# A change to a kernel

A Trainium2 kernel in raw Bass. Each change is traced through the code before it is run; then its result is given, and at the end why.

## The inputs

From the reference program:

~~~python
kernel_name = 'mk_flamingo_gated_d2_seqx_r8_370c61'
~~~

The reference program's inputs, by name, type and shape:

~~~text
x: float32 [64, 64, 128]
ctx_1024: float32 [64, 64, 128]
g_xattn: float32 [2]
g_ffn: float32 [2]
L0_xattn_wq_w: float32 [128, 128]
L0_xattn_wq_b: float32 [128]
L0_xattn_wk_w: float32 [128, 128]
L0_xattn_wk_b: float32 [128]
L0_xattn_wv_w: float32 [128, 128]
L0_xattn_wv_b: float32 [128]
L0_xattn_wo_w: float32 [128, 128]
L0_xattn_wo_b: float32 [128]
L0_ffn_Wg: float32 [128, 8]
L0_ffn_W1: float32 [8, 128, 256]
L0_ffn_W2: float32 [8, 128, 256]
L0_ffn_W3: float32 [8, 256, 128]
L1_xattn_w_sim: float32 [384]
L1_xattn_b_sim: float32 [1]
L1_xattn_W_qv: float32 [512, 128]
L1_xattn_b_qv: float32 [128]
L1_ffn_Wg: float32 [8, 128]
L1_ffn_bg: float32 [8]
L1_ffn_W1: float32 [8, 64, 128]
L1_ffn_W2: float32 [8, 128, 64]
~~~

## The kernel

This version passes the check below. Parts that the changes do not touch are left out, as marked.

~~~python
from contextlib import ExitStack
import numpy as np
import concourse.bass as bass
from concourse import mybir
F32 = mybir.dt.float32
BF16 = mybir.dt.bfloat16
F32R = mybir.dt.float32r
U32 = mybir.dt.uint32
ACT = mybir.ActivationFunctionType
ALU = mybir.AluOpType
AX = mybir.AxisListType.X
P = 128
D = 128
L = 64
NH = 16
DH = D // NH
NG = 4
HG = NH // NG
# ... lines 19 to 22 left out
TOKENS = 64 * L
# ... lines 24 to 28 left out
PACK = 10
# ... lines 30 to 37 left out
CH = TOKENS // P
UA = CH // 2
UH = UA // HALVES
UT = UH + 3
U4 = CH // 4
# ... lines 43 to 50 stand in the diff
    0, 128, 132, 134, 142, 144, 272, 288, 352, 354, 356, 358)
C_N = C_BD + 2 * NB
R_BO, R_BQV, R_BG = 0, 128, 256
R_N = 264
def constants():
# ... lines 56 to 58 left out
    c[p, C_KM + (p % 32) // DH] = 1
# ... lines 60 to 70 left out
    half = PACK // 2
# ... lines 72 to 74 left out
    far = np.zeros((2, P + 4 * P), np.float32)
# ... lines 76 to 81 left out
def flamingo(nc, x, ctx_tok, ctx_t, wq, wk, wv, wo, cols, rows, gates, consts, far,
             f0_wg, f0_w12, f0_w3, wqv, f1_wg, f1_w1, f1_w2, out):
    with ExitStack() as stack:
        def sb(name, shape, dt=F32):
            return stack.enter_context(nc.sbuf_tensor(name, shape, dt))
        def sem(name):
            return stack.enter_context(nc.semaphore(name))
        xs = sb("xs", [P, CH, D])
        ln = sb("ln", [P, CH, 2])
        cst = sb("cst", [P, C_N])
        colv = sb("colv", [P, 6])
        rowv = sb("rowv", [P, R_N])
        rsum = sb("rsum", [P, 2, D])
        rpart = sb("rpart", [P, 3, 2, D], BF16)
        rbias = sb("rbias", [P, 2, D], BF16)
        gate = sb("gate", [P, 5])
        tg = sb("tg", [P, 4])
        bvb = sb("bvb", [P, P])
        farf = sb("farf", [2, 5 * P])
        farb = sb("farb", [2, 5 * P], BF16)
        half = sb("half", [P, 4])
        stat = sb("stat", [P, 2, 4, 6])
        mv = sb("mv", [P, 2, 4, 2])
        ve = sb("ve", [P, 2, 4])
        wq_s, wk_s, wv_s, wo_s = (sb(n, [P, D]) for n in ("wq_s", "wk_s", "wv_s", "wo_s"))
        wv_eo = sb("wv_eo", [P, 2, D])
        bqs = sb("bqs", [P, 1])
        bkm = sb("bkm", [P, HG])
        xn = sb("xn", [P, 2, 4, D])
        cT = sb("cT", [P, 2, 4 * P])
        xT = sb("xT", [P, 2, 4 * P])
        QK = sb("QK", [P, U4, 4 * P])
        QT = QK[:, 0:U4 // 2, :].rearrange("p u (a t) -> p (u a) t", t=2 * P).rearrange("p (s g) t -> p s g t", s=2)
        Kb = QK[:, U4 // 2:U4, :].rearrange("p u (a t) -> p (u a) t", t=2 * P).rearrange("p (s g) t -> p s g t", s=2)
# ... lines 116 to 123 left out
        f0g_s = sb("f0g_s", [P, E])
# ... lines 125 to 209 left out
        def xc(u):
            return (xT[:, 0, :], xT[:, 1, :], PT[:, 2, :], PT[:, 3, :])[u % UG]
# ... lines 212 to 215 left out
        ident = cst[:, C_ID:C_ID + P]
        iota = cst[:, C_IO:C_IO + E]
        bank = [stack.enter_context(nc.psum_tensor(f"bank{i}", [P, 512], F32)) for i in range(8)]
# ... lines 219 to 226 stand in the diff
        zeroed = sem("zeroed")
# ... lines 228 to 235 stand in the diff
                names[name] = sem(name)
            return names[name]
        START_AT_ONE = {
# ... lines 239 to 245 stand in the diff
                eng.sem_inc(S(name), 1)
        block = stack.enter_context(nc.Block())
        x_v = x.rearrange("(t p) c -> p t c", p=P)
        out_v = out.rearrange("(t p) c -> p t c", p=P)
        ctx_v = ctx_tok.rearrange("(t p) c -> p t c", p=P)
# ... lines 251 to 257 stand in the diff
            with eng.Fori(0, turns) as i:
                for s in range(2):
                    body(i * 2 + (first + s), s, ahead)
            for u in range(first + 2 * turns, units):
# ... lines 262 to 267 stand in the diff
            with eng.Fori(0, (behind - loop) // 2) as i:
                for k in range(2):
                    it(i * 2 + (loop + k), (loop + k) % 2)
            for u in range(behind, end):
                it(u, u % 2)
        def wait(eng, semaphore, value):
            if not isinstance(value, int) or value > 0:
                eng.wait_ge(semaphore, value)
        def blocks(eng, step, first, last):
            with eng.Fori(0, last - first) as i:
                for q in range(TURN):
# ... lines 279 to 295 stand in the diff
            sp.dma_start(f1g_s[:], f1_wg).then_inc(ld_f1, 16)
            sp.dma_start(f1w1_s[:], f1_w1).then_inc(ld_f1, 16)
            sp.dma_start(f1w2_s[:], f1_w2).then_inc(ld_f1, 16)
            def half_sent(h):
                sp.wait_ge(zeroed, 16 * E * HALVES)
                sp.wait_ge(S("tails"), 16 * E * (h + 1))
                sp.wait_ge(S("table"), h + 1)
                for i in range(2):
                    sp.wait_ge(sent_s[i], 32 * UH * (h + 1))
            def first_of(t):
                return sp.value_load(table[0:1, 1, t:t + 1], min_val=0, max_val=HALVES * ROWS - P)
            def b_load(t, r):
                sp.dma_start(xb[:, t % 4, :], sent[bass.ds(r, P), :]).then_inc(ld_b[t % 4], 16)
            def c_tokens(u):
                sp.wait_ge(S("a_s"), NG * UA)
                sp.dma_start(QK[:, u, :].rearrange("p (c d) -> p c d", d=D), ctx_v[:, 4 * u:4 * u + 4, :]).then_inc(ld_cC, 16)
            def c_columns(u):
                sp.wait_ge(S("a_pt"), NG * UA)
                sp.dma_start(ctxT[:, u, :], ctx_t[:, 4 * P * u:4 * P * (u + 1)]).then_inc(ld_cC, 16)
            for u in range(UA - 2):
                sp.wait_ge(S("a_v"), u + 1)
                sp.dma_start(cT[:, u % 2, 0:2 * P], ctx_t[:, 2 * P * (u + 2):2 * P * (u + 3)]).then_inc(ld_cT[u % 2], 16)
                if u == 1:
                    sp.wait_ge(fill, 11)
                    for h in range(HALVES):
                        for e in range(E):
                            r = h * ROWS + E * REGION + P * e
                            sp.dma_start(sent[r:r + P, :], zero[:]).then_inc(zeroed, 16)
# ... lines 324 to 327 left out
            for t in range(4, NB):
# ... lines 329 to 331 left out
                sp.wait_ge(S("b_xt"), t - 3)
# ... lines 333 to 335 left out
                if 10 <= t < 10 + 4 * U4 and t % 4 == 2:
                    c_columns((t - 10) // 4)
                if 10 <= t < 10 + 4 * U4 and t % 4 == 0:
                    c_tokens((t - 10) // 4)
            with sp.Fori(0, U4, 1) as u:
                sp.wait_ge(S("d_x"), 1 + u * 4 + 4)
                sp.dma_start(out_v[:, bass.ds(u * 4, 4), :], xs[:, bass.ds(u * 4, 4), :]).then_inc(S("stored"), 16)
            sp.wait_ge(S("stored"), 16 * U4)
        @block.gpsimd
        def _(pool):
            start_at_one(pool, "gpsimd")
            for c, value in enumerate((EPS, 1.0, -0.5, float(np.e))):
                nc.gpsimd.memset(half[:, c:c + 1], value).then_inc(fill, 1)
            nc.gpsimd.memset(rbias[:], 0.0).then_inc(fill, 1)
            nc.gpsimd.memset(wv_eo[:], 0.0).then_inc(fill, 1)
            nc.gpsimd.memset(zero[:], 0.0).then_inc(fill, 1)
            nc.gpsimd.memset(onb[:], 1.0).then_inc(fill, 1)
# ... lines 353 to 359 stand in the diff
                h = k % 2
                nc.gpsimd.tensor_tensor(ve[:, h, 0:n], mv[:, h, 0:n, 1], half[:, 0:1].to_broadcast([P, n]), ALU.add).then_inc(S(f"ve{k // 3}"), 1)
                pool.wait_ge(S(f"ve{k // 3}"), stats_units[k] + u + 1)
                nc.gpsimd.tensor_copy(ln[:, bass.ds(u * n, n), 0], mv[:, h, 0:n, 0])
                nc.gpsimd.tensor_tensor(ln[:, bass.ds(u * n, n), 1], ve[:, h, 0:n], half[:, 2:3].to_broadcast([P, n]), ALU.pow).then_inc(S(f"ln{k}"), 1)
            def second_weight(k, u, n):
                pool.wait_ge(S("dif"), gated[k] + u + 1)
                nc.gpsimd.tensor_tensor(pe2[:, 0:n], half[:, 3:4].to_broadcast([P, n]), dif[:, 0:n], ALU.pow).then_inc(S("second"), 1)
            def send(u, s, behind=None):
                wait_alone(pool, S("r_row"), u + 1)
                rows = xr_end if isinstance(u, int) and u == UA - 1 else xr[:, s]
                for k in range(2):
                    for c in range(2):
                        if behind:
                            pool.wait_ge(S("b_xt"), behind[2 * k + c])
                        nc.gpsimd.indirect_dma_start(sent, bass.IndirectOffsetOnAxis(ap=rowu[:, s, 2 * k + c:2 * k + c + 1], axis=0),
                                                     rows[:, c, :], None).then_inc(sent_s[s], 16)
            def fetch(u, columns, *behind):
# ... lines 378 to 383 left out
                for i, j in enumerate(columns):
                    if u < UG:
                        pool.wait_ge(S("b_xt"), NBH + 5 + 35 * (8 * u + j) // 32)
                    else:
# ... lines 388 to 394 stand in the diff
                pool.wait_ge(S("w12_h"), e + 1)
                nc.gpsimd.tensor_tensor(f0w12_l[:, bass.ds(e, 1), :], f0w12_s[:, bass.ds(e, 1), :], f0w12_h[:, bass.ds(e, 1), :],
                                        ALU.subtract).then_inc(S("w12_l"), 1)
# ... lines 398 to 408 left out
            with pool.Fori(0, E // 2) as i:
# ... lines 410 to 440 left out
            def low_part(u):
                pool.wait_ge(S("d_xhs"), u + 1)
                nc.gpsimd.tensor_tensor(xTl[:, u % 2, :], xT[:, u % 2, :], xTh[:, u % 2, :], ALU.subtract).then_inc(S("d_xls"), 1)
# ... lines 444 to 478 left out
            for u in range(UG, U4):
                low_part(u)
                second_weight(3, u, 4)
                if u < U4 - 2:
                    rstd(3, u + 2, 4)
# ... lines 484 to 506 stand in the diff
            def a_pts(u, g):
                a.wait_ge(S("a_pt"), u * 4 + (g + 1))
                if g == 0:
                    a.wait_ge(S("a_pv"), 1 + u)
                nc.scalar.activation(PT[:, g, :], bank[6 + g % 2][:], ACT.Copy).then_inc(S("a_pts"), 1)
# ... lines 512 to 519 stand in the diff
            def it_a(u, s):
                if not isinstance(u, int):
                    a.wait_ge(ld_f0, 32)
                    nc.scalar.activation(f0w12_h[:, bass.ds(u - 3, 1), :], f0w12_s[:, bass.ds(u - 3, 1), :], ACT.Copy).then_inc(S("w12_h"), 1)
                if has(u):
                    a_pts(u, 0)
# ... lines 526 to 532 stand in the diff
                if has(u):
                    a_pts(u, 2)
                    a_pts(u, 3)
# ... lines 536 to 542 stand in the diff
                    a_exp(u + 1, 1 - s, 3)
            pipelined(a, it_a, -3, 3, UT, UA)
# ... lines 545 to 563 left out
            def c_xts(u):
                a.wait_ge(S("c_xt"), u + 1)
                wait(a, S("c_y"), u - 3)
                nc.scalar.activation(xc(u), bank[5][:], ACT.Copy).then_inc(S("c_xts"), 1)
            def c_e3(u):
                a.wait_ge(S("c_xt"), u + 1)
                nc.scalar.activation(e3[:], bank[5][:], ACT.Identity, bias=colv[:, W2S:W2S + 1],
                                     scale=colv[:, W3S:W3S + 1]).then_inc(S("c_e3"), 1)
            def c_exp(u, s):
                a.wait_ge(S("c_nmx"), u + 1)
                for k in range(4):
                    last = nc.scalar.activation(Pc[:, s, k, :], bank[S_BANK[u // UG]][:, P * k:P * (k + 1)], ACT.Exp,
                                                bias=nmx[:, k:k + 1], accum_out=sm[:, s, k:k + 1])
# ... lines 577 to 591 left out
            def d_xts(u):
                a.wait_ge(S("d_xt"), u + 1)
                nc.scalar.activation(xT[:, u % 2, :], bank[5][:], ACT.Copy).then_inc(S("d_xts"), 1)
# ... lines 595 to 614 left out
            for t in range(NB + 3):
# ... lines 616 to 624 left out
                if t == 8:
                    a.wait_ge(ld_f1, 48)
# ... lines 627 to 641 left out
            def d_gelu(u, k):
                a.wait_ge(S("d_h"), u * 4 + (k + 1))
                wait(a, S("d_hgg"), u * 4 + k)
                nc.scalar.activation(hg[:, k % 2, :], bank[(S_BANK[u // UG], 2)[k % 2]][:], ACT.Gelu).then_inc(S("d_gelu"), 1)
            def d_hts(u, k):
                a.wait_ge(S("d_ht"), 1 + u * 4 + (k + 1))
                wait(a, S("d_y"), u * 4 + k)
# ... lines 649 to 678 left out
        def _(v):
            start_at_one(v, "vector")
            def sums(k, u, n):
                wait_alone(v, S(f"mv{k}"), 1 + u * n)
                if k:
                    wait_alone(v, S(WRITTEN[k]), 1 + (u + 1) * WRITES[k])
                for c in range(n):
                    nc.vector.bn_stats(stat[:, k % 2, c, :], xs[:, u * n + c, :]).then_inc(S(f"bn{k // 3}"), 1)
            def moments(k, u, n):
                wait_alone(v, S(f"ln{k}"), 1 + u)
                wait_alone(v, S(f"bn{k // 3}"), CH * (k % 3) + u * n + n)
                for c in range(n):
                    nc.vector.bn_aggr(mv[:, k % 2, c, :], stat[:, k % 2, c, :]).then_inc(S(f"mv{k}"), 1)
# ... lines 692 to 694 left out
            def norm(u, n, dst, signal, k=0):
                if k:
                    v.wait_ge(S(f"ln{k}"), 2 + u)
                for c in range(n):
                    last = nc.vector.tensor_scalar(dst[:, c, :], xs[:, u * n + c, :], ln[:, u * n + c, 0:1],
                                                   ln[:, u * n + c, 1:2], ALU.subtract, ALU.mult)
                last.then_inc(S(signal), 1)
# ... lines 702 to 718 stand in the diff
                                             cst[:, C_VM:C_VM + 2].unsqueeze(1).unsqueeze(1).to_broadcast([P, 4, NH // 2, 2]))
            last.then_inc(prep, 1)
# ... lines 721 to 727 stand in the diff
            nc.vector.tensor_scalar(rowv[:, R_BO:R_BO + D], rowv[:, R_BO:R_BO + D], tg[:, 0:1], None, ALU.mult).then_inc(prep, 1)
            for e in range(2):
                last = nc.vector.tensor_copy(wv_eo[:, e, :].rearrange("p (h e d) -> p h e d", e=2, d=DH)[:, :, e, :],
                                             wv_s[:].rearrange("p (h e d) -> p h e d", e=2, d=DH)[:, :, e, :])
# ... lines 732 to 746 stand in the diff
            def a_vs(u, s):
                v.wait_ge(S("a_v"), u + 1)
# ... lines 749 to 755 left out
            def a_sub(u, s, g):
                v.wait_ge(S("a_max"), u * 4 + (g + 1))
                nc.vector.tensor_tensor(Pr[:, s, g, :].rearrange("p (m k) -> p m k", k=L), scores(g),
                                        mx[:, g, :].unsqueeze(2).to_broadcast([P, 8, L]), ALU.subtract).then_inc(S("a_sub"), 1)
# ... lines 760 to 762 left out
            def a_nrm(u):
                v.wait_ge(S("a_rec"), u + 1)
                o = bank[5][:, 0:NH * 18].rearrange("p (m c) -> p m c", c=18)
                nc.vector.tensor_tensor(att[:].rearrange("p (m e d) -> p m e d", e=2, d=DH),
                                        o[:, :, 0:16].rearrange("p m (e d) -> p m e d", e=2),
                                        rec[:].unsqueeze(3).to_broadcast([P, NH, 2, DH]), ALU.mult).then_inc(S("a_nrm"), 1)
            def a_x(u):
                v.wait_ge(S("a_y"), u + 1)
                xu = xs[:, bass.ds(u * 2, 2), :] if not isinstance(u, int) else xs[:, 2 * u:2 * u + 2, :]
                nc.vector.tensor_tensor(xu, bank[2][:, 2 * P:4 * P].rearrange("p (c d) -> p c d", d=D), xu, ALU.add).then_inc(S("a_x"), 1)
            def logits(k, u, n, scores):
                v.wait_ge(S("lgp"), gated[k] + u + 1)
                if k == 3:
                    nc.vector.tensor_tensor(lg[:, 0:n, :], scores, rowv[:, R_BG:R_BG + E].unsqueeze(1).to_broadcast([P, n, E]),
                                            ALU.add).then_inc(S("lgs"), 1)
# ... lines 778 to 783 left out
            def experts(k, u, n):
                v.wait_ge(S("top"), gated[k] * 2 + u * n + n)
                nc.vector.tensor_tensor(dif[:, 0:n], top[:, 0:n, 1], top[:, 0:n, 0], ALU.subtract).then_inc(S("dif"), 1)
# ... lines 787 to 791 left out
            def one_hot(k, u, n):
                v.wait_ge(S("idf"), gated[k] + u + 1)
                for h in range(2):
                    nc.vector.tensor_tensor(oh[:, h, 0:n, :], iota.unsqueeze(1).to_broadcast([P, n, E]),
                                            idf[:, 0:n, h:h + 1].to_broadcast([P, n, E]), ALU.is_equal).then_inc(S("oh"), 1)
            def denominator(k, u, n):
                v.wait_ge(S("second"), gated[k] + u + 1)
                nc.vector.tensor_scalar(den[:, 0:n], pe2[:, 0:n], 1.0, None, ALU.add).then_inc(S("den"), 1)
# ... lines 800 to 802 left out
            def first_weight(k, u, n, g, factor, w1):
                v.wait_ge(S("den"), gated[k] * 2 + u * 2 + 2)
                nc.vector.tensor_scalar(w1, den[:, 0:n], tg[:, g:g + 1], factor, ALU.mult, ALU.mult).then_inc(S("w"), 1)
            def second_weight(k, u, n, w1, w2):
                v.wait_ge(S("w"), gated[k] * 2 + u * 2 + 1)
                nc.vector.tensor_tensor(w2, w1, pe2[:, 0:n], ALU.mult).then_inc(S("w"), 1)
# ... lines 809 to 812 left out
            def r_mask(w):
                v.wait_ge(S("oh"), w * 2 + 2)
                nc.vector.tensor_tensor(chosen[:], oh[:, 0, 0:2, :], oh[:, 1, 0:2, :], ALU.add).then_inc(S("r_m"), 1)
            def r_pos(w):
# ... lines 817 to 820 left out
                nc.vector.tensor_tensor(pos[:], bank[3][:, RK:RK + 2 * E].rearrange("p (c e) -> p c e", e=E),
                                        run[:].unsqueeze(1).to_broadcast([P, 2, E]), ALU.add).then_inc(S("r_pos"), 1)
            def r_own(w):
                v.wait_ge(S("r_pos"), w + 1)
                nc.vector.tensor_tensor(ohp[:], oh[:, :, 0:2, :], pos[:].unsqueeze(1).to_broadcast([P, 2, 2, E]), ALU.mult).then_inc(S("r_ohp"), 1)
# ... lines 826 to 841 left out
            def t_count(h):
# ... lines 843 to 846 left out
                if h == 0:
                    v.wait_ge(S("tail"), 1)
                    nc.vector.tensor_copy(run[:], cst[:, C_RG + E:C_RG + 2 * E]).then_inc(S("r_new"), 1)
# ... lines 850 to 877 left out
            def t_first(h):
# ... lines 879 to 883 left out
                nc.vector.scalar_tensor_tensor(first_row[:, h:h + 1], ej[:], float(REGION), cn[:], ALU.mult, ALU.add).then_inc(S("t_col"), 1)
# ... lines 885 to 902 left out
            def back_shift(h):
                stepped()
                then(nc.vector.tensor_tensor(eqd[:], eqd[:], shift[:, h, :].unsqueeze(1).to_broadcast([P, 4 * UH, E]), ALU.mult))
            def back_row(h):
                stepped()
                then(nc.vector.tensor_reduce(bkf[:], eqd[:], AX, ALU.add))
                stepped()
                nc.vector.tensor_tensor(half_of(back, h), half_of(kept_row, h), bkf[:], ALU.add).then_inc(S("back"), 1)
            def kept_weight(w, k):
                return kept_w[:, bass.ds(w, 1), 2 * k:2 * k + 2].rearrange("p a c -> p (a c)")
            def it_a(u, s):
                if isinstance(u, int) and u == UT:
                    t_count(0)
                if isinstance(u, int) and u == UT + 1:
                    t_read(0)
                if has(u - 3):
                    r_pos(u - 3)
                    denominator(1, u - 3, 2)
                    r_own(u - 3)
# ... lines 922 to 934 stand in the diff
                if has(u - 2):
                    r_ln(u - 2, s)
# ... lines 937 to 940 left out
                if isinstance(u, int) and u == UT:
# ... lines 942 to 944 left out
                if isinstance(u, int) and u == UT:
# ... lines 946 to 948 left out
                if isinstance(u, int) and u == UT:
# ... lines 950 to 964 left out
                if isinstance(u, int) and u == UT:
# ... lines 966 to 977 left out
                    experts(1, u - 2, 2)
                if has(u - 1):
# ... lines 980 to 985 stand in the diff
                    r_mask(u - 2)
# ... lines 987 to 993 stand in the diff
                    v.wait_ge(S("b_xts"), t + 1)
                    nc.vector.tensor_tensor(xbl[:, k, :], bank[4][:, 0:P], xbh[:, k, :], ALU.subtract).then_inc(S("b_xls"), 1)
                if first >= 1 and last >= -1:
# ... lines 997 to 999 left out
                    nc.vector.tensor_tensor(act[:, 1 - k, :], sil[:, 1 - k, :], bank[1 - k][:, HID:2 * HID], ALU.mult).then_inc(S("b_act"), 1)
# ... lines 1001 to 1038 left out
            def c_nmx(u):
                v.wait_ge(S("c_rmx"), u + 1)
                nc.vector.tensor_scalar(nmx[:], rmx[:], -1.0, None, ALU.mult).then_inc(S("c_nmx"), 1)
                nc.vector.tensor_scalar(mcol[:], rmx[:], gate[:, 4:5], None, ALU.add).then_inc(S("c_mcol"), 1)
# ... lines 1043 to 1047 left out
            def c_bsub(u):
                v.wait_ge(S("c_bm"), u + 1)
                nc.vector.tensor_tensor(brow[:], maxima(u), bm[:].unsqueeze(2).to_broadcast([4, 2, L]), ALU.subtract).then_inc(S("c_bsub"), 1)
            def c_bs(u):
                v.wait_ge(S("c_bexp"), u + 1)
                nc.vector.tensor_reduce(bs[:], brow[:], AX, ALU.add).then_inc(S("c_bs"), 1)
# ... lines 1054 to 1056 left out
            def c_wrow(u):
                v.wait_ge(S("c_bs"), u * 2 + 2)
                nc.vector.tensor_tensor(wrow[:].rearrange("p (b l) -> p b l", l=L), brow[:],
                                        br[:].unsqueeze(2).to_broadcast([4, 2, L]), ALU.mult).then_inc(S("c_wrow"), 1)
            def c_wbd(u):
                v.wait_ge(S("c_wt"), u + 1)
                nc.vector.tensor_tensor(wbd[:], bank[OWN_BANK[u // UG]][:, 4:8].unsqueeze(2).to_broadcast([P, 4, 2]),
                                        cst[:, C_BI:C_BI + 2].unsqueeze(1).to_broadcast([P, 4, 2]), ALU.mult).then_inc(S("c_wbd"), 1)
# ... lines 1065 to 1067 left out
            def c_ehc(u, s):
                v.wait_ge(S("c_hcs"), u + 1)
                nc.vector.tensor_tensor(ehc[:, s, :].rearrange("p (b l) -> p b l", l=L),
                                        xc(u).rearrange("p (b l) -> p b l", l=L),
                                        hc[:].unsqueeze(2).to_broadcast([P, 8, L]), ALU.mult).then_inc(S("c_ehc"), 1)
# ... lines 1073 to 1335 left out
            for end in (UG, U4):
# ... lines 1337 to 1340 left out
                norm(first + 1, 4, xn[:, 1], "d_ln", 3)
# ... lines 1342 to 1350 left out
                    it_d(u, end)
        @block.tensor
# ... lines 1353 to 1360 stand in the diff
                last.then_inc(S(done), 1)
# ... lines 1362 to 1370 stand in the diff
                for b in range(4):
                    for e in range(2):
                        last = mm(bank[5][L * e:L * (e + 1), P * b:P * (b + 1)], cT[:, s, L * b:L * (b + 1)],
                                  wv_eo[:, e, :], start=True, stop=True)
                last.then_inc(S("a_v"), 1)
# ... lines 1376 to 1386 stand in the diff
                        t = P * p + L * b
                        last = mm(bank[g % 2][L * b:L * (b + 1), 256 * p:256 * (p + 1)], QT[:, s, g, t:t + L],
                                  Kb[:, s, :, t:t + L], start=True, stop=True)
                last.then_inc(S("a_s"), 1)
            def a_pt(u, s, g):
                pe.wait_ge(S("a_exp"), u * 4 + (g + 1))
                wait(pe, S("a_pts"), u * 4 + g)
                transposes("a_pt", bank[6 + g % 2], lambda c: Pr[:, s, g, P * c:P * (c + 1)], 4)
            def a_pv(u, s, g):
# ... lines 1396 to 1398 left out
                for p in range(2):
                    for h in range(2):
                        for b in range(2):
                            m = (p * 8 + 2 * g + h) * 18
                            c = P * (2 * p + h) + L * b
                            last = mm(bank[5][L * b:L * (b + 1), m:m + 18], PT[:, g, c:c + L],
# ... lines 1405 to 1420 left out
            def r_x(w, s):
                pe.wait_ge(S("r_ln"), w + 1)
                pe.wait_ge(S("r_run"), w + 1)
                rows = xr_end if isinstance(w, int) and w == UA - 1 else xr[:, s]
                transposes("r_xt", bank[3], lambda c: rows[:, c, :], 2)
            def r_lg(w):
                pe.wait_ge(S("r_xts"), w + 1)
                for c in range(2):
                    last = mm(bank[3][:, 2 * P + E * c:2 * P + E * (c + 1)], xT[:, 1, P * c:P * (c + 1)], f0g_s[:], start=True, stop=True)
                last.then_inc(S("lgp"), 1)
            def r_rank(w):
                pe.wait_ge(S("r_m"), w + 1)
                of = [bank[3][:, RK + E * c:RK + E * (c + 1)] for c in range(3)]
                mm(of[0], upb[:], chosen[:, 0, :], start=True, stop=True)
                mm(of[1], onb[:], chosen[:, 0, :], start=True, stop=False)
                mm(of[1], upb[:], chosen[:, 1, :], start=False, stop=True)
                mm(of[2], onb[:], chosen[:, 0, :], start=True, stop=False)
                mm(of[2], onb[:], chosen[:, 1, :], start=False, stop=True).then_inc(S("r_rank"), 1)
            def t_row(h):
                n = NW if h == 0 else NB - NW
                pe.wait_ge(S("t_col"), h + 1)
                mm(bank[3][0:1, TB:TB + NBH], first_row[:, h:h + 1], cst[:, C_ID + h * NBH:C_ID + (h + 1) * NBH], start=True, stop=True)
                for k in range(2):
# ... lines 1444 to 1457 stand in the diff
                    a_v(u, s)
                if has(u + 1):
# ... lines 1460 to 1466 stand in the diff
                if has(u - 2):
                    r_x(u - 2, s)
                if has(u):
# ... lines 1470 to 1477 stand in the diff
                    a_y(u - 1)
                if has(u - 2):
                    r_lg(u - 2)
                if has(u + 1):
                    a_s(u + 1, 1 - s, 3)
                if has(u):
                    a_pv(u, s, 0)
                    a_pv(u, s, 1)
                    a_pv(u, s, 2)
                    a_pv(u, s, 3)
                if isinstance(u, int) and u == UT:
                    pe.wait_ge(S("lgs"), u - 1)
                    t_row(0)
            pipelined(pe, it_a, -3, 3, UT, UA)
            pe.wait_ge(S("table"), 1)
            pe.wait_ge(ld_f0, 32)
# ... lines 1494 to 1505 left out
            def b_step(t):
# ... lines 1507 to 1513 left out
                if first >= 1 and last >= -1:
# ... lines 1515 to 1519 left out
                    mm(bank[1 - k][:], xbl[:, 1 - k, :], high, start=False, stop=True).then_inc(S("b_hg"), 1)
# ... lines 1521 to 1731 left out
def kernel(**inputs):
# ... lines 1733 to 1735 left out
    consts, far = constants()
# ... lines 1737 to 1766 left out
~~~

## The check

Each version is built for the chip and then run in the instruction-level simulator with its race detector on. The run must end, and the outputs must be finite and agree with the reference within bounds. A version can fail by a data race, a semaphore race, a deadlock, NaN or inf, wrong values, a read of memory that it has not written, or a refusal by the build. The simulator fills memory that was never written with NaN and refuses most reads of bytes that still belong to an earlier tile. The race detector takes semaphore waits and drains, with what follows from them, as order. Queue order serves between TensorE's matmuls and transposes, except in the row-tile case below; on another engine it does not order a compute instruction's write after an earlier compute instruction's read, whatever the distance. It also counts as data races, when nothing orders them, two engines on one PSUM bank and 32-partition quadrant, reads included; two matmuls from different row tiles of one tiling mode into one bank and quadrant; and two Pool instructions in which different Q7 cores both read or both write the same 16 partitions, the cores being counted from each operand's start partition. A wait on an engine's compute instruction covers its earlier compute instructions. Most reads of SBUF or PSUM bytes last written under another tensor's name are refused, padding included.

## Change 1, to the kernel above

~~~diff
--- before.py
+++ after.py
@@ -43,8 +43,8 @@
 UG = U4 // HALVES
 S_BANK, OWN_BANK = (7, 3), (3, 7)
 LG_FIRST = 2
-X_FIRST = (0, 4, 12, 20, CH)
-stats_units = {0: 0, 1: U4, 2: U4 + UA, 3: 0}
+X_FIRST = (0, 2, 4, 12, CH)
+stats_units = {0: 1, 1: U4 + 1, 2: U4 + UA + 1, 3: 0}
 gated = {1: 0, 3: UA}
 BQ, BK, BV, W1S, W2S, W3S = range(6)
 C_ID, C_KM, C_VM, C_IO, C_BI, C_UP, C_RG, C_TR, C_P, C_RW, C_MK, C_BD = (
@@ -219,8 +219,8 @@
         sent = nc.dram_tensor("sent", (HALVES * ROWS, D), F32, kind="Internal").ap()
         done = [nc.dram_tensor(f"done{h}", (NBH * P, D), F32, kind="Internal").ap() for h in range(HALVES)]
         ld_x = [sem(f"ld_x{i}") for i in range(4)]
-        ld_small, ld_attn, ld_f0g, ld_f0, ld_c, ld_f1 = (
-            sem(n) for n in ("ld_small", "ld_attn", "ld_f0g", "ld_f0", "ld_c", "ld_f1"))
+        ld_first, ld_small, ld_attn, ld_f0, ld_c, ld_f1 = (
+            sem(n) for n in ("ld_first", "ld_small", "ld_attn", "ld_f0", "ld_c", "ld_f1"))
         ld_cT = [sem(f"ld_cT{i}") for i in range(2)]
         ld_cC = sem("ld_cC")
         sent_s = [sem(f"sent{i}") for i in range(2)]
@@ -228,8 +228,7 @@
         ld_b = [sem(f"ld_b{i}") for i in range(4)]
         st_b = [sem(f"st_b{i}") for i in range(4)]
         back_s = [sem(f"back{i}") for i in range(3)]
-        fill, prep, prep_pe, prep_act, prep_b0 = (
-            sem(n) for n in ("fill", "prep", "prep_pe", "prep_act", "prep_b0"))
+        fill, prep, prep_pe, prep_act = (sem(n) for n in ("fill", "prep", "prep_pe", "prep_act"))
         names = {}
         def S(name):
             if name not in names:
@@ -239,7 +238,7 @@
             "vector": ("a_x", "a_nrm", "c_x", "c_sum", "d_hgg", "d_x", "mv0", "mv1", "mv2", "mv3"),
             "scalar": ("a_pts", "d_gelu", "d_hts"),
             "tensor": ("a_pv", "d_ht", "d_y"),
-            "gpsimd": ("ln0", "ln1", "ln2", "ln3"),
+            "gpsimd": ("ln1", "ln2", "ln3"),
         }
         def start_at_one(eng, which):
             for name in START_AT_ONE[which]:
@@ -251,7 +250,7 @@
         def wait_alone(eng, semaphore, value):
             if not isinstance(value, int):
                 eng.compute_val(value)
-            eng.wait_ge(ld_small, 80)
+            eng.wait_ge(ld_small, 64)
             eng.wait_ge(semaphore, value)
         def skewed(eng, units, first, ahead, body):
             turns = (units - first - ahead) // 2
@@ -262,6 +261,8 @@
                 body(u, (u - first) % 2, units - 1 - u)
         def has(u, units=UA):
             return not isinstance(u, int) or 0 <= u < units
+        def begun(u):
+            return isinstance(u, int) and u <= -2
         def pipelined(eng, it, first, loop, behind, end):
             for u in range(first, loop):
                 it(u, u % 2)
@@ -279,17 +280,22 @@
                     step(i * TURN + (TURN * first + q), q, TURN, 4)
         @block.sync
         def _(sp):
-            sp.dma_start(xs[:, 0:4, :], x_v[:, 0:4, :]).then_inc(ld_x[0], 16)
-            sp.dma_start(cst[:], consts).then_inc(ld_small, 16)
-            sp.dma_start(colv[:], cols).then_inc(ld_small, 16)
-            sp.dma_start(rowv[:], rows.partition_broadcast(P)).then_inc(ld_small, 16)
-            sp.dma_start(gate[:], gates.partition_broadcast(P)).then_inc(ld_small, 16)
-            sp.dma_start(farf[:], far).then_inc(ld_small, 16)
-            for s in range(2):
-                sp.dma_start(cT[:, s, 0:2 * P], ctx_t[:, 2 * P * s:2 * P * (s + 1)]).then_inc(ld_cT[s], 16)
-            for i in range(1, 4):
+            def x_load(i):
                 some = slice(X_FIRST[i], X_FIRST[i + 1])
                 sp.dma_start(xs[:, some, :], x_v[:, some, :]).then_inc(ld_x[i], 16)
+            def first_columns(s):
+                sp.dma_start(cT[:, s, 0:2 * P], ctx_t[:, 2 * P * s:2 * P * (s + 1)]).then_inc(ld_cT[s], 16)
+            x_load(0)
+            sp.dma_start(cst[:], consts).then_inc(ld_first, 16)
+            first_columns(0)
+            x_load(1)
+            first_columns(1)
+            sp.dma_start(gate[:], gates.partition_broadcast(P)).then_inc(ld_small, 16)
+            x_load(2)
+            sp.dma_start(rowv[:], rows.partition_broadcast(P)).then_inc(ld_small, 16)
+            sp.dma_start(farf[:], far).then_inc(ld_small, 16)
+            sp.dma_start(f0g_s[:], f0_wg).then_inc(ld_small, 16)
+            x_load(3)
             sp.dma_start(f0w12_s[:], f0_w12).then_inc(ld_f0, 16)
             sp.dma_start(f0w3_s[:], f0_w3).then_inc(ld_f0, 16)
             sp.dma_start(wqv_s[:], wqv).then_inc(ld_c, 16)
@@ -353,7 +359,6 @@
             nc.gpsimd.memset(chosen[:], 0.0).then_inc(fill, 1)
             nc.gpsimd.memset(QK[:, 0:U4 // 2, :], 0.0).then_inc(fill, 1)
             nc.gpsimd.memset(w1c[:], 0.0).then_inc(fill, 1)
-            pool.dma_start(f0g_s[:], f0_wg).then_inc(ld_f0g, 16)
             pool.wait_ge(fill, 11)
             def rstd(k, u, n):
                 pool.wait_ge(S(f"mv{k}"), 1 + u * n + n)
@@ -388,7 +393,13 @@
                         pool.wait_ge(S(behind[i][0]), behind[i][1])
                     nc.gpsimd.indirect_dma_start(yg[:, s, j, :], None, done[u // (U4 // HALVES)],
                                                  bass.IndirectOffsetOnAxis(ap=gidx[:, s, j:j + 1], axis=0)).then_inc(back_s[s], 16)
-            with pool.Fori(0, U4) as u:
+            for i in range(2):
+                two = slice(2 * i, 2 * i + 2)
+                pool.wait_ge(S("mv0"), 1 + 2 * i + 2)
+                nc.gpsimd.tensor_tensor(ve[:, 0, two], mv[:, 0, two, 1], half[:, 0:1].to_broadcast([P, 2]), ALU.add).then_inc(S("ve0"), 1)
+                pool.wait_ge(S("ve0"), i + 1)
+                nc.gpsimd.tensor_tensor(ln[:, two, 1], ve[:, 0, two], half[:, 2:3].to_broadcast([P, 2]), ALU.pow).then_inc(S("ln0"), 1)
+            with pool.Fori(1, U4) as u:
                 rstd(0, u, 4)
             rstd(1, 0, 2)
             def w12_low(e):
@@ -484,23 +495,36 @@
         @block.scalar
         def _(a):
             start_at_one(a, "scalar")
-            for w_s, w in ((wq_s, wq), (wk_s, wk), (wv_s, wv), (wo_s, wo)):
-                a.dma_start(w_s[:], w).then_inc(ld_attn, 16)
-            a.wait_ge(ld_small, 80)
-            nc.scalar.activation(tg[:], gate[:, 0:4], ACT.Tanh).then_inc(prep_act, 1)
+            a.dma_start(colv[:], cols).then_inc(ld_first, 16)
+            for w_s, w, signal in ((wk_s, wk, ld_first), (wq_s, wq, ld_first), (wv_s, wv, ld_attn), (wo_s, wo, ld_attn)):
+                a.dma_start(w_s[:], w).then_inc(signal, 16)
+            a.wait_ge(ld_first, 64)
             nc.scalar.activation(bqs[:], colv[:, BQ:BQ + 1], ACT.Copy, scale=float(DH) ** -0.5).then_inc(prep_act, 1)
             def a_xts(u):
                 a.wait_ge(S("a_xt"), u + 1)
                 nc.scalar.activation(xT[:, 0, 0:2 * P], bank[4][:, 0:2 * P], ACT.Copy).then_inc(S("a_xts"), 1)
+            def a_qs(s, g):
+                rows_g = slice(32 * g, 32 * (g + 1))
+                return nc.scalar.activation(QT[rows_g, s, g, :], bank[4][rows_g, 0:2 * P], ACT.Identity, bias=bqs[rows_g], scale=float(DH) ** -0.5)
+            def a_ks(s, keys):
+                for j in range(HG):
+                    last = nc.scalar.activation(Kb[:, s, j, :], keys, ACT.Identity,
+                                                bias=bkm[:, j:j + 1], scale=cst[:, C_KM + j:C_KM + j + 1])
+                return last
             def a_qks(u, s):
                 a.wait_ge(S("a_qk"), u + 1)
                 for g in range(NG):
-                    rows_g = slice(32 * g, 32 * (g + 1))
-                    nc.scalar.activation(QT[rows_g, s, g, :], bank[4][rows_g, 0:2 * P], ACT.Identity, bias=bqs[rows_g], scale=float(DH) ** -0.5)
-                for j in range(HG):
-                    last = nc.scalar.activation(Kb[:, s, j, :], bank[4][:, 2 * P:4 * P], ACT.Identity,
-                                                bias=bkm[:, j:j + 1], scale=cst[:, C_KM + j:C_KM + j + 1])
-                last.then_inc(S("a_qks"), 1)
+                    a_qs(s, g)
+                a_ks(s, bank[4][:, 2 * P:4 * P]).then_inc(S("a_qks"), 1)
+            def first_keys():
+                a.wait_ge(prep_pe, 1)
+                a.wait_ge(prep, 1)
+                a_ks(0, bank[7][:, 0:2 * P])
+            def first_queries():
+                a.wait_ge(S("a_qk"), 1)
+                a.wait_ge(fill, 11)
+                for g in range(NG):
+                    a_qs(0, g).then_inc(prep_act, 1)
             def a_exp(u, s, g):
                 a.wait_ge(S("a_sub"), u * 4 + (g + 1))
                 nc.scalar.activation(Pr[:, s, g, :], Pr[:, s, g, :], ACT.Exp).then_inc(S("a_exp"), 1)
@@ -512,8 +536,11 @@
             def a_ats(u):
                 a.wait_ge(S("a_at"), u + 1)
                 nc.scalar.activation(attT[:], bank[2][:, 0:2 * P], ACT.Copy).then_inc(S("a_ats"), 1)
-            a.wait_ge(prep, 3)
-            a.wait_ge(fill, 11)
+            first_keys()
+            a_xts(0)
+            first_queries()
+            a.wait_ge(ld_small, 64)
+            nc.scalar.activation(tg[:], gate[:, 0:4], ACT.Tanh).then_inc(prep_act, 1)
             def r_xts(v):
                 a.wait_ge(S("r_xt"), v + 1)
                 nc.scalar.activation(xT[:, 1, 0:2 * P], bank[3][:, 0:2 * P], ACT.Copy).then_inc(S("r_xts"), 1)
@@ -526,7 +553,7 @@
                     a_pts(u, 1)
                 if has(u - 1):
                     a_ats(u - 1)
-                if has(u + 2):
+                if has(u + 2) and not begun(u):
                     a_xts(u + 2)
                 if has(u - 2):
                     r_xts(u - 2)
@@ -536,7 +563,7 @@
                 if has(u + 1):
                     a_exp(u + 1, 1 - s, 0)
                     a_exp(u + 1, 1 - s, 1)
-                if has(u + 2):
+                if has(u + 2) and not begun(u):
                     a_qks(u + 2, s)
                 if has(u + 1):
                     a_exp(u + 1, 1 - s, 2)
@@ -702,17 +729,28 @@
             def first_stats(u):
                 v.wait_ge(ld_x[sum(4 * u >= t for t in X_FIRST[1:])], 16)
                 stats(0, u, 4)
-            def first_group():
-                v.wait_ge(ld_x[0], 16)
-                for c in range(4):
+            def first_tiles(i):
+                v.wait_ge(ld_x[i], 16)
+                for c in range(2 * i, 2 * i + 2):
                     nc.vector.bn_stats(stat[:, 0, c, :], xs[:, c, :]).then_inc(S("bn0"), 1)
-                v.wait_ge(S("bn0"), 4)
-                for c in range(4):
+                v.wait_ge(S("bn0"), 2 * i + 2)
+                for c in range(2 * i, 2 * i + 2):
                     nc.vector.bn_aggr(mv[:, 0, c, :], stat[:, 0, c, :]).then_inc(S("mv0"), 1)
-            first_group()
-            v.wait_ge(ld_small, 80)
-            v.wait_ge(prep_act, 2)
+            def first_norm(i):
+                v.wait_ge(S("mv0"), 1 + 2 * i + 2)
+                v.wait_ge(S("ln0"), i + 1)
+                for c in range(2):
+                    t = 2 * i + c
+                    last = nc.vector.tensor_scalar(xn[:, i, c, :], xs[:, t, :], mv[:, 0, t, 0:1], ln[:, t, 1:2], ALU.subtract, ALU.mult)
+                last.then_inc(S("a_ln"), 1)
+            first_tiles(0)
+            v.wait_ge(ld_first, 64)
             nc.vector.tensor_scalar(bkm[:], cst[:, C_KM:C_KM + HG], colv[:, BK:BK + 1], None, ALU.mult).then_inc(prep, 1)
+            first_tiles(1)
+            first_norm(0)
+            first_norm(1)
+            v.wait_ge(ld_small, 64)
+            v.wait_ge(prep_act, NG + 2)
             nc.vector.tensor_scalar(rsum[:, 1, :], rowv[:, R_BQV:R_BQV + D], tg[:, 1:2], None, ALU.mult).then_inc(prep, 1)
             for s in range(2):
                 last = nc.vector.tensor_copy(Vb[:, s, :, :, 16:18],
@@ -721,7 +759,7 @@
             nc.vector.tensor_copy(farb[:], farf[:]).then_inc(prep, 1)
             nc.vector.tensor_copy(upb[:], cst[:, C_UP:C_UP + P]).then_inc(S("r_prep"), 1)
             nc.vector.tensor_copy(run[:], cst[:, C_RG:C_RG + E]).then_inc(S("r_run"), 1)
-            v.wait_ge(ld_attn, 64)
+            v.wait_ge(ld_attn, 32)
             v.wait_ge(fill, 11)
             nc.vector.tensor_copy(bvb[:], colv[:, BV:BV + 1].to_broadcast([P, P]))
             nc.vector.tensor_scalar(wo_s[:], wo_s[:], tg[:, 0:1], None, ALU.mult).then_inc(prep, 1)
@@ -732,15 +770,15 @@
             last.then_inc(prep, 1)
             nc.vector.tensor_copy(w1c[:].rearrange("p c m -> p (c m)")[:, 0:16:5], colv[:, W1S:W1S + 1].to_broadcast([P, 4])).then_inc(prep, 1)
             def split_biases():
-                v.wait_ge(prep_pe, 1)
-                nc.vector.tensor_tensor(rsum[:, 0, :], bank[7][:, 0:D], rowv[:, R_BO:R_BO + D], ALU.add).then_inc(prep_b0, 1)
-                v.wait_ge(prep_b0, 1)
+                v.wait_ge(prep_pe, 2)
+                nc.vector.tensor_tensor(rsum[:, 0, :], bank[5][:, 0:D], rowv[:, R_BO:R_BO + D], ALU.add).then_inc(S("rpart"), 1)
+                v.wait_ge(S("rpart"), 1)
                 for k in range(3):
                     nc.vector.tensor_copy(rpart[:, k], rsum[:]).then_inc(S("rpart"), 1)
-                    v.wait_ge(S("rpart"), 2 * k + 1)
+                    v.wait_ge(S("rpart"), 2 * k + 2)
                     if k < 2:
                         nc.vector.tensor_tensor(rsum[:], rsum[:], rpart[:, k], ALU.subtract).then_inc(S("rpart"), 1)
-                        v.wait_ge(S("rpart"), 2 * k + 2)
+                        v.wait_ge(S("rpart"), 2 * k + 3)
                 for k in range(3):
                     last = nc.vector.tensor_copy(rbias[32 * k:32 * k + 1], rpart[32 * k:32 * k + 1, k])
                 last.then_inc(S("rbias"), 1)
@@ -922,13 +960,11 @@
                     r_sum(u - 3)
                     inverse(1, u - 3, 2)
                     r_keep(u - 3, 1 - s)
-                if has(u + 3):
+                if has(u + 3) and not begun(u):
                     wait(v, S("a_xt"), u + 2)
                     if isinstance(u, int):
                         v.wait_ge(S("ln0"), 2 + (u + 3) // 2)
                     norm(u + 3, 2, xn[:, 1 - s], "a_ln")
-                if isinstance(u, int) and u == -3:
-                    split_biases()
                 if isinstance(u, int) and -2 <= u < 2:
                     for group in ((1,), (2, 3), (4, 5), (6, 7))[u + 2]:
                         first_stats(group)
@@ -980,6 +1016,8 @@
                     moments(1, u - 1, 2)
                 if has(u + 1):
                     a_sub(u + 1, 1 - s, 3)
+                if isinstance(u, int) and u == -1:
+                    split_biases()
                 if has(u - 2):
                     as_float(1, u - 2, 2)
                     one_hot(1, u - 2, 2)
@@ -987,7 +1025,8 @@
                 if has(u):
                     a_rec(u)
                     a_nrm(u)
-            pipelined(v, it_a, -3, 3, UT, UA)
+            for u in range(-3, UA):
+                it_a(u, u % 2)
             def b_step(t, q, first, last):
                 k = q % 2
                 if last >= 0:
@@ -1353,8 +1392,6 @@
         def _(pe):
             start_at_one(pe, "tensor")
             mm = nc.tensor.matmul
-            pe.wait_ge(prep, 7)
-            mm(bank[7][:, 0:D], bvb[:], wo_s[:], start=True, stop=True).then_inc(prep_pe, 1)
             def transposes(done, dst, src, n):
                 for c in range(n):
                     last = nc.tensor.transpose(dst[:, P * c:P * (c + 1)], src(c), ident)
@@ -1362,9 +1399,19 @@
             def unread(b, n):
                 for _ in range(n):
                     mm(bank[b][:], onb[:], rbias[:, 1:2, :].to_broadcast([P, 4, D]), start=True, stop=True)
+            def output_bias():
+                pe.wait_ge(prep, 7)
+                mm(bank[5][:, 0:D], bvb[:], wo_s[:], start=True, stop=True).then_inc(prep_pe, 1)
+            def a_k(s, keys):
+                return mm(keys, wk_s[:], cT[:, s, 0:2 * P], start=True, stop=True)
+            def a_q():
+                return mm(bank[4][:, 0:2 * P], wq_s[:], xT[:, 0, 0:2 * P], start=True, stop=True)
             def a_xt(u, s):
                 pe.wait_ge(S("a_ln"), u + 1)
-                wait(pe, S("a_qks"), u)
+                if isinstance(u, int) and u == 1:
+                    pe.wait_ge(prep_act, NG + 1)
+                else:
+                    wait(pe, S("a_qks"), u - 1)
                 transposes("a_xt", bank[4], lambda c: xn[:, s, c, :], 2)
             def a_v(u, s):
                 pe.wait_ge(S("a_nrm"), 1 + u)
@@ -1376,11 +1423,13 @@
             def a_qk(u, s):
                 pe.wait_ge(S("a_xts"), u + 1)
                 pe.wait_ge(ld_cT[s], (u - s) * 8 + 16)
-                mm(bank[4][:, 0:2 * P], wq_s[:], xT[:, 0, 0:2 * P], start=True, stop=True)
-                mm(bank[4][:, 2 * P:4 * P], wk_s[:], cT[:, s, 0:2 * P], start=True, stop=True).then_inc(S("a_qk"), 1)
+                a_q()
+                a_k(s, bank[4][:, 2 * P:4 * P]).then_inc(S("a_qk"), 1)
             def a_s(u, s, g):
-                if g == 0:
-                    pe.wait_ge(S("a_qks"), u + 1)
+                if isinstance(u, int) and u == 0:
+                    pe.wait_ge(prep_act, g + 2)
+                elif g == 0:
+                    pe.wait_ge(S("a_qks"), u)
                 wait(pe, S("a_sub"), u * 4 + (g - 1))
                 for p in range(2):
                     for b in range(2):
@@ -1444,14 +1493,29 @@
                     w = C_BD + k * NB + h * NW
                     last = mm(bank[3][0:1, TB + NBH + n * k:TB + NBH + n * (k + 1)], en[:, h:h + 1], cst[:, w:w + n], start=True, stop=True)
                 last.then_inc(S("t_row"), 1)
-            pe.wait_ge(S("r_prep"), 1)
-            pe.wait_ge(ld_f0g, 16)
+            pe.wait_ge(fill, 8)
+            unread(6, 8)
+            pe.wait_ge(ld_first, 64)
+            pe.wait_ge(ld_cT[0], 16)
+            a_k(0, bank[7][:, 0:2 * P]).then_inc(prep_pe, 1)
+            unread(6, 2)
+            a_xt(0, 0)
+            unread(6, 2)
+            pe.wait_ge(S("a_xts"), 1)
+            a_q().then_inc(S("a_qk"), 1)
+            unread(6, 3)
             def it_a(u, s):
                 if has(u):
                     a_pt(u, s, 0)
                     a_pt(u, s, 1)
                 if isinstance(u, int) and u == UT + 1:
                     pe.wait_ge(S("table"), 1)
+                if isinstance(u, int) and u == 0:
+                    pe.wait_ge(prep, 7)
+                    pe.wait_ge(S("rpart"), 1)
+                if isinstance(u, int) and u == 2:
+                    pe.wait_ge(S("r_prep"), 1)
+                    pe.wait_ge(ld_small, 64)
                 if has(u - 3):
                     r_rank(u - 3)
                 if has(u):
@@ -1460,7 +1524,7 @@
                     a_s(u + 1, 1 - s, 0)
                 if has(u - 1):
                     a_at(u - 1)
-                if has(u + 2):
+                if has(u + 2) and not begun(u):
                     a_xt(u + 2, s)
                 if has(u + 1):
                     a_s(u + 1, 1 - s, 1)
@@ -1470,8 +1534,10 @@
                     a_pt(u, s, 2)
                 if has(u + 1):
                     a_s(u + 1, 1 - s, 2)
-                if has(u + 2):
+                if has(u + 2) and not begun(u):
                     a_qk(u + 2, s)
+                if isinstance(u, int) and u == -1:
+                    output_bias()
                 if has(u):
                     a_pt(u, s, 3)
                 if has(u - 1):
~~~

### Trace

1. Hunks in order.
- X_FIRST becomes (0,2,4,12,CH) and stats_units shifts by 1.
- `ld_first` replaces `ld_f0g`, and `prep_b0` goes.
- `ln0` no longer starts at one; `wait_alone` waits ld_small 64; `begun` is new.
- SP loads are reordered. f0g_s moves from Pool to SP.
- Pool gets a two-tile rstd for tiles 0..3, and its loop starts at 1.
- Scalar: new load signals, `first_keys`, `first_queries`, later tanh.
- Vector: `first_tiles`, `first_norm`, `split_biases` moved to u=-1 on bank 5, loop unrolled.
- PE: `unread(6,..)`, early a_k into bank 7, a_xt/a_q of unit 0, shifted a_qks counts, moved waits.

2. Sizes: CH=32, U4=8, UA=16. UT=11, since the old loop (3 to UT by pairs) and UH=8 agree.

3. DMA totals.
- ld_first: cst, colv, wk, wq = 64; every wait on it is 64.
- ld_small: gate, rowv, farf, f0g = 64; waits 64.
- ld_attn: wv, wo = 32; waits 32.
- Each is a full total, so no partial count is trusted. f0g_s is first read in r_lg(0) at PE u=2, after `pe.wait_ge(ld_small, 64)`.

4. x loads. `first_tiles(i)` waits ld_x[i] and reads tiles 2i, 2i+1, which match slices 0:2 and 2:4. `first_stats(1)`: 4>=2 and 4>=4 give index 2, tiles 4..11. Group 3 gives 12>=12, index 3. All groups are covered.

5. Pool statistics. mv0 starts at 1. Pool waits 3 (two aggregates), then 5. ve0 becomes 1, 2; ln0 becomes 1, 2. rstd(0,1) waits ve0 >= 1+1+1 = 3, its own increment. After u=7, ve0=9, and k=1 waits U4+1+0+1 = 10. ln0 ends at 9. moments(0,1) waits ln0 >= 2. The last norm, unit 15 at u=12, waits 2+7 = 9. All counts meet.

6. Can ve be overwritten while a pow still reads it? The i=1 pair uses ve[2:4]. rstd(0,1) writes ve[0:4] after mv0 >= 9, and those aggregates waited ln0 >= 2, so both pows are complete.

7. Does moments(0,1) overwrite mv[:,0,2:4] against first_norm(1)'s read on the same Vector queue? moments first waits bn0 >= 8. Those bn_stats follow first_norm(1), so the wait covers it. stat is rewritten after mv0 >= 5, behind the first bn_aggr.

8. Mean column: ln[:,0:4,0] is no longer written for units 0 and 1. `first_norm` takes the mean from mv, and ordinary norm begins at unit 2 (u=-1), so the unwritten bytes are unread; rstd(1,..) writes both columns later.

9. PE start. fill>=8 counts half x4, rbias, wv_eo, zero, onb: both `unread` operands are written. Bank 6 has no reader until a_pts. rbias is later written by `split_biases` after prep_pe 2, which PE raises behind all the unreads.

10. Unit 0 chain.
- a_k waits ld_first and ld_cT[0], writes bank 7, prep_pe=1.
- Scalar waits prep_pe 1 and prep 1 (bkm), then writes Kb slot 0.
- a_xt(0) waits a_ln 1; a_xts(0) waits a_xt 1; a_q waits a_xts 1; a_qs waits a_qk 1 and fill 11, the QT memset.
- Tanh waits only ld_small; Vector then waits prep_act 6 = bqs + four a_qs + tanh. Vector's a_ln 1 came before that wait, so no cycle.

11. Is bqs, written and read on Scalar, ordered? Queue order would not suffice: the Trainium skill's VectorE page reports a ScalarE accumulator output read stale by the next op. Here first_queries waits a_qk 1, raised by PE after a_xts 1, a Scalar increment later than bqs. That closes it.

12. a_s(0,g) waits prep_act g+2: g=0 gives 2, the first a_qs; g=3 gives 5. The keys precede these on Scalar and are covered. The zero rows of QT are ordered through Scalar's fill 11.

13. Shifted counts. a_qks is 1 after unit 1. a_xt(1) waits prep_act 5, so every bank 4 read is over. a_xt(2) waits a_qks 1; a_s(1,0) waits 1; a_s(15,0) waits 15, the total. xT for unit 1 is rewritten behind Scalar's a_qk 1 wait.

14. xn slots. Unit 0 is in slot 0 and unit 1 in slot 1; PE a_xt(1) at u=-1 has s=1. norm(2) at u=-1 writes slot 0 after a_xt >= 1.

15. Bias. prep: bkm 1, rsum 2, Vb 3, farb 4, wo_s 5, rowv 6, wv_eo 7. output_bias waits 7, with bvb covered, and writes bank 5. Vector waits prep_pe 2, reads bank 5, raises rpart 1. PE at u=0 waits rpart 1 before a_v(0) writes bank 5. rpart then runs 2,3,4,5,6 against waits 2,3,4,5,6. rowv's own write is ordered through prep 7 and prep_pe 2. rsum[:,1] is covered by rpart 1.

16. Cycle at u=-1? PE runs a_s(0,0), a_xt(1), a_s(0,1), a_s(0,2), a_qk(1), output_bias, a_s(0,3). Vector reaches split_biases after a_sub(0,3). output_bias needs only prep 7, raised before Vector's loop. a_qk(1) needs a_xts(1), which Scalar issues before any exp of unit 0. PE's rpart wait at u=0 needs a_sub(0,3), whose scores are already issued. No cycle.

17. Bank 7 is next written by a_pt(0,..,1), after a_exp 2 on Scalar, later than first_keys. Bank 6 likewise stays PE only until then.

18. Removed PE waits: prep 7 returns before a_v(0) and covers Vb and wv_eo; r_prep returns at u=2, ahead of r_rank(0) at u=3.

19. Vector unroll: u=3..10 become ints. Printed int branches act at u=UT, UT+1, -2..1 and -1, plus norm's ln0 wait, whose highest value is 9 of 9. Parts of it_a and any further waits on a_qks, rpart or ld_attn are left out and cannot be judged.

20. Weighing: no fault found. The riskiest new access is bank 5, shared by output_bias, split_biases and a_v(0); `pe.wait_ge(S("rpart"), 1)` closes it. bqs is next, closed by the a_qk wait. The forecast is a pass, the left-out lines being the remaining doubt.

Verdict before the run: it passes the check (chance of passing: 82 in 100).

### Result

The version passed the check. It also gave the right result on a Trainium2 chip.

## Why change 1 passed

A near version failed with a data race:

~~~text
PsumBankConflict: PSUM bank conflict (core 0): PE WRITE(bank4) and the earlier Activation READ(bank4) both use PSUM bank 4, partitions 0-31, and nothing orders them: the earlier instruction is Activation instruction #7 and engine PE is only synchronized with Activation instructions through #0.
Prior Instruction I-2369 : ACT Activation wait:S[prep]>=1 out=[dt.float32@QK_set+2048:[[4096, 128], [1, 256]]] in=[dt.float32@bank4_set+256:[[512, 128], [1, 256]], dt.float32@bkm_set:[[4, 128], [1, 1]], dt.float32@cst_set+128:[[518, 128], [1, 1]], 0] func=ActivationFunctionType.Identity 
[cut]
~~~

From that version to this one (the hunks that bear on the fault; 3 others are left out):

~~~diff
--- before.py
+++ after.py
@@ -507,7 +507,7 @@
                 rows_g = slice(32 * g, 32 * (g + 1))
                 return nc.scalar.activation(QT[rows_g, s, g, :], bank[4][rows_g, 0:2 * P], ACT.Identity, bias=bqs[rows_g], scale=float(DH) ** -0.5)
-            def a_ks(s):
+            def a_ks(s, keys):
                 for j in range(HG):
-                    last = nc.scalar.activation(Kb[:, s, j, :], bank[4][:, 2 * P:4 * P], ACT.Identity,
+                    last = nc.scalar.activation(Kb[:, s, j, :], keys, ACT.Identity,
                                                 bias=bkm[:, j:j + 1], scale=cst[:, C_KM + j:C_KM + j + 1])
                 return last
@@ -516,9 +516,9 @@
                 for g in range(NG):
                     a_qs(s, g)
-                a_ks(s).then_inc(S("a_qks"), 1)
+                a_ks(s, bank[4][:, 2 * P:4 * P]).then_inc(S("a_qks"), 1)
             def first_keys():
                 a.wait_ge(prep_pe, 1)
                 a.wait_ge(prep, 1)
-                a_ks(0)
+                a_ks(0, bank[7][:, 0:2 * P])
             def first_queries():
                 a.wait_ge(S("a_qk"), 1)
@@ -1402,7 +1402,7 @@
             def output_bias():
                 pe.wait_ge(prep, 7)
-                mm(bank[7][:, 0:D], bvb[:], wo_s[:], start=True, stop=True).then_inc(prep_pe, 1)
-            def a_k(s):
-                return mm(bank[4][:, 2 * P:4 * P], wk_s[:], cT[:, s, 0:2 * P], start=True, stop=True)
+                mm(bank[5][:, 0:D], bvb[:], wo_s[:], start=True, stop=True).then_inc(prep_pe, 1)
+            def a_k(s, keys):
+                return mm(keys, wk_s[:], cT[:, s, 0:2 * P], start=True, stop=True)
             def a_q():
                 return mm(bank[4][:, 0:2 * P], wq_s[:], xT[:, 0, 0:2 * P], start=True, stop=True)
@@ -1498,5 +1498,5 @@
             pe.wait_ge(ld_first, 64)
             pe.wait_ge(ld_cT[0], 16)
-            a_k(0).then_inc(prep_pe, 1)
+            a_k(0, bank[7][:, 0:2 * P]).then_inc(prep_pe, 1)
             unread(6, 2)
             a_xt(0, 0)
~~~

The early start of unit 0 could most easily have broken between PE and Scalar at the first keys. `a_xt(0, 0)` is held only by `pe.wait_ge(S("a_ln"), u + 1)`; its other wait asks `a_qks` for -1, and `wait` drops it. PE may therefore transpose into `bank[4]` columns 0 to 255 while Scalar still runs `first_keys`.

This version is safe because `a_k(0, bank[7][:, 0:2 * P])` and `a_ks(0, bank[7][:, 0:2 * P])` keep those keys out of bank 4. Bank 7 is next written by `a_pt(0, .., 1)`, which waits for `a_exp` 2, later on Scalar.

In the near version both used `bank[4][:, 2 * P:4 * P]`. The message names I-2369, waiting for `prep` 1 and reading `bank4_set+256` into `QK_set+2048`: the j=0 copy of `first_keys`. The PE write is not printed; likely it is the first transpose of `a_xt(0, 0)`. Disjoint columns do not help. The deciding rule, in the message, the stated check and the Trainium skill's PSUM page, is that two engines may not use one bank and 32-partition quadrant unordered.

With bank 7 holding keys, the bias product moved to bank 5, where `pe.wait_ge(S("rpart"), 1)` orders `a_v(0)` after Vector's read. What happens without that wait is not run.

The trace in hindsight. The forecast was right. Steps 10, 13 and 17 decided it: keys in bank 7, later bank 4 writes behind `prep_act` 5, bank 7 rewritten only after `a_exp` 2. Step 20 ranks bank 5 as the riskiest access, while the near run failed on bank 4 at unit 0; no step asks why `a_xt(0, 0)` may write bank 4 with no wait for `first_keys`, though step 10 records the bank that makes this safe. Bank 5's order in step 15 stands. The pass settles step 19's doubt about left-out `it_a` lines and further waits, for this check.

To carry over. When a prologue computes the first unit early and its usual buffer wait falls away, list every access of another engine to the same PSUM bank and quadrant, disjoint columns included, and find the wait or the separate bank that keeps each apart.
